# A change to a kernel

A Trainium2 kernel in raw Bass. Each change is traced through the code before it is run; then its result is given, and at the end why.

## The inputs

From the reference program:

~~~python
kernel_name = 'mk_decoder_postln_d1_seqx_r4_3c7790'
~~~

The reference program's inputs, by name, type and shape:

~~~text
x: float32 [4, 1024, 256]
ctx_768: float32 [4, 77, 192]
mask_BxS_bk0: bool [4, 1024]
L0_attn_Wqkv: float32 [768, 256]
L0_attn_Wout: float32 [256, 256]
L0_attn_Wpos: float32 [16, 4]
L0_attn_coeffs: float32 [4, 101]
L0_xattn_Wq: float32 [256, 256]
L0_xattn_Wkv: float32 [512, 192]
L0_ffn_Wg: float32 [8, 256]
L0_ffn_W1: float32 [8, 512, 256]
L0_ffn_b1: float32 [8, 512]
L0_ffn_A1: float32 [8, 16, 256]
L0_ffn_B1: float32 [8, 512, 16]
L0_ffn_W2: float32 [8, 256, 512]
L0_ffn_b2: float32 [8, 256]
L0_ffn_A2: float32 [8, 16, 512]
L0_ffn_B2: float32 [8, 256, 16]
L0_ffn_W3: float32 [8, 512, 256]
L0_ffn_b3: float32 [8, 512]
L0_ffn_A3: float32 [8, 16, 256]
L0_ffn_B3: float32 [8, 512, 16]
~~~

## The kernel

This version passes the check below. Parts that the changes do not touch are left out, as marked.

~~~python
import math
from contextlib import ExitStack
import numpy as np
import concourse.bass as bass
from concourse import mybir
F32 = mybir.dt.float32
BF16 = mybir.dt.bfloat16
I32 = mybir.dt.int32
U8 = mybir.dt.uint8
ALU = mybir.AluOpType
ACT = mybir.ActivationFunctionType
AXX = mybir.AxisListType.X
RMAX = bass.bass_isa.ReduceOp.max
P = 128
B, S, D = 4, 1024, 256
T = B * S
H, HD = 16, 16
KT = D // P
HG, HPG = 4, 4
SLOTS = 6
ROWS = SLOTS * HD
# ... lines 22 to 24 left out
CH = 512
NCH = T // CH
JT = S // P
IH = S // CH
STEPS = JT * IH
STRIP = S + (JT - 1) * P
# ... lines 31 to 34 left out
NK, CD = 77, 192
NKB = HPG * NK
TT = CH // P
NTT = T // P
E_, HID, R = 8, 512, 16
# ... lines 40 to 45 stand in the diff
RANKS = 2 * E_
LOW = 16
WSIZE = E_ * KT * HID
GROUPS = HPG - 1
def part_rows(stack, hg, b, row, n):
    return bass.AP(stack.tensor, (hg // 2) * ((NORM_ROW + 1) * 8 * T) + (hg % 2) * (4 * T) + b * S + row * 8 * T,
                   [[8 * T, n], [T, HPG], [1, S]])
def load_slots(eng, stack, rows, parts, hg, b, done):
    for slot, part in enumerate(parts):
        eng.dma_start(rows[slot * HD:(slot + 1) * HD, :, :], part_rows(stack, hg, b, part * HD, HD)).then_inc(done, 16)
def load_strips(eng, io, strips, hg, h=0, n=HPG):
    lines = bass.AP(io["line"].tensor, (hg * HPG + h) * 2 * S, [[1, P], [2 * S, n], [1, STRIP]])
    return eng.dma_start(strips[:, h:h + n, :], lines)
def load_factors(eng, io, factors, hg, h=0, n=2):
    lines = bass.AP(io["factor_line"].tensor, (hg * HPG + 2 + h) * 2 * S, [[1, P], [2 * S, n], [1, STRIP]])
    return eng.dma_start(factors[:, h:h + n, :], lines)
def load_queries(eng, io, sa, m):
    load_slots(eng, io["qstack"], sa["q"][m % 2], Q_PARTS, m // B, m % B, sa["loaded"][m % 2])
    eng.dma_start(sa["q"][m % 2][ROWS:ROWS + 1, :, :], part_rows(io["qstack"], m // B, m % B, NORM_ROW, 1)
# ... lines 65 to 70 stand in the diff
HEAD_LOADS = 16 * (2 * SLOTS + 2)
def attention_space(nc, ctx):
    def sb(name, shape, dt=F32):
# ... lines 74 to 82 stand in the diff
        "loaded": [sem(f"loaded{i}") for i in range(2)],
        "strips_loaded": [sem(f"strips_loaded{i}") for i in range(2)],
        "factors_loaded": [sem(f"factors_loaded{i}") for i in range(2)],
        "front_stored": sem("front_stored"), "keys_shifted": sem("keys_shifted"), "pv_done": sem("pv_done"),
        "o_copied": sem("o_copied"), "o_stored": [sem(f"o_stored{i}") for i in range(2)],
# ... lines 88 to 94 left out
def front(nc, io, cc, cs, sa, block):
    with ExitStack() as ctx:
        def sb(name, shape, dt=F32):
            return ctx.enter_context(nc.sbuf_tensor("qp_" + name, shape, dt))
        def sem(name):
            return ctx.enter_context(nc.semaphore("qp_" + name))
# ... lines 101 to 108 left out
        ones_row = sb("ones_row", [P, S], BF16)
# ... lines 110 to 114 left out
        onehot = sb("onehot", [RES, 2 * S])
        combined = sb("combined", [TAPS, H])
        table = sb("table", [RES, H])
        line = sb("line", [H, 2 * S])
# ... lines 119 to 136 left out
        column = [D, D + P, 0, P]
        use = {name: j for j, name in enumerate(SPARE)}
# ... lines 139 to 145 left out
        def _(sp):
# ... lines 147 to 154 left out
            def prefetch(c, u):
                if c == 3:
                    (load_queries, load_keys, load_values, strip_of(0))[u](sp, io, sa, 0)
                elif c == 4:
                    (strip_of(1), strip_of(2), strip_of(3), factor_of(0))[u](sp, io, sa, 0)
                elif c == 5:
                    if u == 0:
                        factor_of(1)(sp, io, sa, 0)
                    else:
                        (load_queries, load_keys, load_values)[u - 1](sp, io, sa, 1)
            def strip_of(h):
                def load(eng, io, sa, hg):
                    if h == 0:
                        eng.wait_ge(line_stored, 16)
                    load_strips(eng, io, sa["strips"], hg, h, 1).then_inc(sa["strips_loaded"][0], 16)
                return load
            def factor_of(h):
                def load(eng, io, sa, hg):
                    if h == 0:
                        eng.wait_ge(factor_stored, 16)
                    load_factors(eng, io, sa["factors"], hg, h, 1).then_inc(sa["factors_loaded"][0], 16)
                return load
            def store(c):
                for u in range(4):
                    dst = (io["kstack"] if u < 2 else io["qstack"])[u % 2]
                    for part, ready in ((0, hi_done), (1, mid_done), (2, lo_done)):
                        sp.wait_ge(ready, 4 * c + u + 1)
                        sp.dma_start(dst[part * P:(part + 1) * P, bass.ts(c, CH)],
                                     parts[u][:, part, :]).then_inc(unit_stored[u], 16)
# ... lines 184 to 207 left out
            sp.sem_inc(sa["front_stored"], 1)
        @block.tensor
        def _(pe):
# ... lines 211 to 253 left out
            def unit(c, u):
# ... lines 255 to 257 left out
                for k in range(KT):
                    last = nc.tensor.matmul(ps_u[u][:, :], w[:, k, column[u]:column[u] + P], x[c % 2][:, k, :],
# ... lines 260 to 342 left out
        def _(dve):
            nc.vector.memset(ones_row[ROWS:ROWS + 1, :], 1.0).then_inc(shift_set, 1)
# ... lines 345 to 441 left out
            for i in range(2):
                for h in range(HPG):
                    nc.vector.tensor_scalar(sa["k"][i][ROWS:ROWS + 1, h, :], ones_row[ROWS:ROWS + 1, :],
                                            k_top[ROWS:ROWS + 1, 3:4], None, ALU.mult).then_inc(sa["keys_shifted"], 1)
# ... lines 446 to 457 left out
NSTEP = HG * B * STEPS
def is_factor(s, half):
    return half == 1 and s % JT in BY_FACTOR
def factors_before(s):
    return s // JT * len(BY_FACTOR) + sum(j < s % JT for j in BY_FACTOR)
def sums_before(s, half):
    return 2 * s + half - factors_before(s)
def self_attention(nc, io, cc, sa, block):
    with ExitStack() as ctx:
        def sb(name, shape, dt=F32):
            return ctx.enter_context(nc.sbuf_tensor("sa_" + name, shape, dt))
        def sem(name):
            return ctx.enter_context(nc.semaphore("sa_" + name))
        RING, LAG = 4, 3
        q, k, v, loaded = sa["q"], sa["k"], sa["v"], sa["loaded"]
        strips_loaded, factors_loaded = sa["strips_loaded"], sa["factors_loaded"]
# ... lines 474 to 480 stand in the diff
        sum_scores, factor_scores, added, exp_done, factor_exp, weighted = (
            sem(n) for n in ("sum_scores", "factor_scores", "added", "exp_done", "factor_exp", "weighted"))
        emptied = sem("emptied")
        front_stored, keys_shifted, pv_done, o_copied, o_stored = (
            sa[n] for n in ("front_stored", "keys_shifted", "pv_done", "o_copied", "o_stored"))
        @block.sync
        def _(sp):
            def load(m):
                sp.wait_ge(pv_done, STEPS * (m - 1))
                load_queries(sp, io, sa, m)
                load_keys(sp, io, sa, m)
                load_values(sp, io, sa, m)
            def load_bias(hg):
                if hg >= 2:
                    sp.wait_ge(pv_done, B * STEPS * (hg - 1))
                load_strips(sp, io, strips[hg % 2], hg).then_inc(strips_loaded[hg % 2], 16)
                load_factors(sp, io, factors[hg % 2], hg).then_inc(factors_loaded[hg % 2], 16)
# ... lines 498 to 506 stand in the diff
                    b = column // IH
# ... lines 508 to 519 stand in the diff
        def _(pe):
            def scores(s):
                m, ih, jt = s // STEPS, (s // JT) % IH, s % JT
                if s % STEPS == 0:
# ... lines 524 to 539 left out
            def values(s):
                m, n, jt = s // STEPS, s // JT, s % JT
                if s == 0:
                    pe.wait_ge(emptied, 2)
                if jt == 0 and n >= 2:
                    pe.wait_ge(o_copied, n - 1)
                pe.wait_ge(exp_done, s + 1)
                if is_factor(s, 1):
                    pe.wait_ge(weighted, factors_before(s) + 1)
                for h in range(HPG):
                    last = nc.tensor.matmul(ps_o[n % 2][32 * h:32 * h + VW, :], v[m % 2][:, jt, VW * h:VW * (h + 1)],
                                            probs[s % RING][:, h, :], start=(jt == 0), stop=(jt == JT - 1))
                last.then_inc(pv_done, 1)
            pe.wait_ge(keys_shifted, 2 * HPG)
            for s in range(NSTEP + LAG):
                if s < NSTEP:
# ... lines 556 to 559 left out
        def _(dve):
# ... lines 561 to 563 left out
            def copy_out(n):
                dve.wait_ge(pv_done, JT * (n + 1))
                if n >= 2:
                    dve.wait_ge(o_stored[n % 2], 16 * (n // 2))
                nc.vector.tensor_copy(o_out[n % 2][:, :], ps_o[n % 2][:, :]).then_inc(o_copied, 1)
            for s in range(NSTEP):
                hg, ih, jt = s // (B * STEPS), (s // JT) % IH, s % JT
                c1 = STRIP - (ih * CH + (JT - 1 - jt) * P)
                if s % (B * STEPS) == 0:
                    dve.wait_ge(strips_loaded[hg % 2], (16 * HPG if hg % 2 == 0 else 16) + 16 * (hg // 2))
                if s >= RING:
                    dve.wait_ge(pv_done, s - RING + 1)
                for half in range(2):
                    if not is_factor(s, half):
                        dve.wait_ge(sum_scores, sums_before(s, half) + 1)
                        nc.vector.tensor_tensor(probs[s % RING][:, 2 * half:2 * half + 2, :],
                                                ps_sum[sums_before(s, half) % 2][:, :, :],
                                                strips[hg % 2][:, 2 * half:2 * half + 2, c1 - CH:c1][:, :, ::-1],
# ... lines 582 to 588 stand in the diff
            copy_out(NSTEP // JT - 1)
        @block.scalar
        def _(act):
            def exp_of_scores(s):
# ... lines 593 to 597 left out
            def exp_of_sums(s):
                heads = 2 if is_factor(s, 1) else HPG
                act.wait_ge(added, sums_before(s, 0) + heads // 2)
                nc.scalar.activation(probs[s % RING][:, 0:heads, :], probs[s % RING][:, 0:heads, :], ACT.Exp,
                                     scale=0.25).then_inc(exp_done, 1)
            act.wait_ge(front_stored, 1)
            for s in range(NSTEP + 1):
                if s < NSTEP and is_factor(s, 1):
# ... lines 606 to 609 left out
        def _(pool):
            pool.wait_ge(front_stored, 1)
            for s in range(NSTEP):
                hg, ih, jt = s // (B * STEPS), (s // JT) % IH, s % JT
                c1 = STRIP - (ih * CH + (JT - 1 - jt) * P)
                if s % (B * STEPS) == 0:
                    pool.wait_ge(factors_loaded[hg % 2], (32 if hg % 2 == 0 else 16) + 16 * (hg // 2))
                if is_factor(s, 1):
                    pool.wait_ge(factor_exp, factors_before(s) + 1)
                    nc.gpsimd.tensor_tensor(probs[s % RING][:, 2:4, :], probs[s % RING][:, 2:4, :],
                                            factors[hg % 2][:, :, c1 - CH:c1][:, :, ::-1], ALU.mult).then_inc(weighted, 1)
class CrossSpace:
    def __init__(self, arena):
        self.arena, self.used = arena, 0
    def take(self, rows, *shape):
        size = math.prod(shape)
        flat = self.arena[0:rows, self.used:self.used + size]
        self.used += size
        if len(shape) == 1:
            return flat
        names = "abc"[:len(shape)]
        sizes = dict(zip(names[1:], shape[1:]))
        return flat.rearrange("p (" + " ".join(names) + ") -> p " + " ".join(names), **sizes)
def cross_constants(nc, ctx):
    arena = ctx.enter_context(nc.sbuf_tensor("arena", [P, ARENA], F32))
    space = CrossSpace(arena)
    cc = {
# ... lines 637 to 642 left out
        "oc0": space.take(P, KT, CH), "recb0": space.take(P, KT, CH), "x10": space.take(P, TT, D),
        "flag": ctx.enter_context(nc.sbuf_tensor("flag", [P, 1], I32)),
        "w_loaded": ctx.enter_context(nc.semaphore("cross_w_loaded")),
        "den_loaded": ctx.enter_context(nc.semaphore("den_loaded")),
        "rec_done": ctx.enter_context(nc.semaphore("rec_done")),
        "rec_stored": ctx.enter_context(nc.semaphore("rec_stored")),
        "oc0_loaded": ctx.enter_context(nc.semaphore("oc0_loaded")),
        "x10_loaded": ctx.enter_context(nc.semaphore("x10_loaded")),
    }
    return cc
def cross_setup_space(nc, ctx):
    def sb(name, shape, dt=F32):
        return ctx.enter_context(nc.sbuf_tensor("cs_" + name, shape, dt))
# ... lines 656 to 672 left out
def den_rows(io, b):
    return bass.AP(io["oT"].tensor, HD * T + b * S, [[32 * T, H], [P, 8], [1, P]])
def rec_rows(io, b):
    return bass.AP(io["rec"].tensor, b * S, [[T, H], [P, 8], [1, P]])
def load_outputs(eng, io, oc, recb, n, done):
    tok = n * CH
    for k in range(KT):
        eng.dma_start(oc[:, k, :], bass.AP(io["oT"].tensor, tok + k * 2 * P * T,
                                           [[32 * T, 8], [T, HD], [1, CH]])).then_inc(done, 16)
        eng.dma_start(recb[:, k, :], bass.AP(io["rec"].tensor, tok + k * 8 * T,
                                             [[T, 8], [0, HD], [1, CH]])).then_inc(done, 16)
def load_residual(eng, io, x1, n, done):
    eng.dma_start(x1[:, :, :], io["x"][n * CH:(n + 1) * CH, :].rearrange("(t p) d -> p t d", p=P)).then_inc(done, 16)
# ... lines 686 to 698 left out
PAIRS = H // 2
# ... lines 700 to 702 left out
def misc_uses():
    order = [("project", 0, 0), ("project", 0, 1), ("x1T", 0, 0), ("x1T", 0, 1), ("q", 0, 0), ("q", 0, 1)]
    for n in range(NCH):
        after, before = n >= 1, n + 1 < NCH
# ... lines 707 to 715 left out
    return {use: i for i, use in enumerate(order)}
def low_pairs():
    return [(w, k, q, i) for w in range(2) for k in range(KT) for q in range(2) for i in range(2)]
def w2_pairs():
    return [(q, i, m) for q in range(2) for i in range(2) for m in range(2)]
def routing_space(nc, ctx):
    def sb(name, shape, dt=F32):
        return ctx.enter_context(nc.sbuf_tensor("ro_" + name, shape, dt))
# ... lines 724 to 741 left out
def load_routing_constants(eng, io, ro, done):
    for dst, name in ROUTING_CONSTANTS:
        eng.dma_start(ro[dst][:, :], io[name]).then_inc(done, 16)
def choose(nc, step, ro, c):
    t = slice(c * TT, (c + 1) * TT)
    logits, hot, before = ro["logits"][:, t, :], ro["hot"], ro["before"]
# ... lines 748 to 778 left out
def store_x2(eng, io, x2_all, c, done):
    eng.dma_start(io["y_sum"][c * CH:(c + 1) * CH, :].rearrange("(t p) d -> p t d", p=P),
# ... lines 781 to 799 left out
def tabulate(nc, release, step, ro, ps, scratch):
    space = CrossSpace(scratch)
    passed, part = space.take(P, NT, E_ - 1), space.take(P, NT, E_ - 1)
# ... lines 803 to 828 left out
    for n in range(4):
        step(nc.vector.tensor_tensor(part, passed, gaps[:, n, :].unsqueeze(1).to_broadcast([P, NT, E_ - 1]), ALU.mult))
        step(nc.vector.tensor_reduce(sums[n], part, AXX, ALU.add))
# ... lines 832 to 852 left out
def big_views(big):
    space = CrossSpace(big)
    return {"w1": space.take(P, E_, KT, HID), "w3": space.take(P, E_, KT, HID), "w2": space.take(P, E_, HID // P, D),
            "b13": space.take(P, E_, 2, HID)}
def cross_block(nc, io, cc, sa, ro, x2_all, big, stage, block):
    with ExitStack() as ctx:
        def sb(name, shape, dt=F32):
            return ctx.enter_context(nc.sbuf_tensor("cb_" + name, shape, dt))
        def sem(name):
            return ctx.enter_context(nc.semaphore("cb_" + name))
# ... lines 863 to 865 left out
        views = big_views(big)
        w13, w2, b13 = (views["w1"], views["w3"]), views["w2"], views["b13"]
        space = CrossSpace(big[:, 2 * WSIZE:])
        pT_rows = space.take(P, GROUPS * HPG, CH)
        pT, oT = pT_rows[0:NK, :, :], space.take(P, HG, CH)
        oc = [cc["oc0"], space.take(P, KT, CH)]
# ... lines 872 to 879 stand in the diff
        stats = [sb(f"stats{i}", [P, TT, 6]) for i in range(2)]
        moments = [sb(f"moments{i}", [P, TT, 4]) for i in range(2)]
        rstd = [sb(f"rstd{i}", [P, TT]) for i in range(2)]
        rstd_masked = [sb(f"rstd_masked{i}", [P, TT]) for i in range(2)]
# ... lines 884 to 888 left out
        ps_l = [ctx.enter_context(nc.psum_tensor(f"cb_l{i}", [P, 2, 512], F32)) for i in range(2)]
# ... lines 890 to 892 left out
        OH, OTOK, ATT = 0, HG, HG + TT
# ... lines 894 to 896 left out
        l_filled, exp_done = sem("l_filled"), sem("exp_done")
        o_loaded = [cc["oc0_loaded"], sem("o_loaded1")]
        x_loaded = [cc["x10_loaded"], sem("x_loaded1")]
        set_up, scaled, kept, masked = (sem(n) for n in ("set_up", "scaled", "kept", "masked"))
        dve_done, var_done, rstd_done, rstd_masked_done = (
# ... lines 902 to 908 stand in the diff
        chosen, placed, weighed, weights_exp = (ro[n] for n in ("chosen", "placed", "weighed", "weights_exp"))
        def bank(kind, n, part):
            return ps_misc[misc[kind, n, part] % 2]
        def wait_bank(eng, kind, n, part):
            use = misc[kind, n, part]
            if use >= 2:
                eng.wait_ge(misc_drained[use % 2], use // 2)
        def wait_filled(eng, kind, n, part):
            eng.wait_ge(misc_filled, misc[kind, n, part] + 1)
        def wait_drained(eng, kind, n, part):
            use = misc[kind, n, part]
            eng.wait_ge(misc_drained[use % 2], use // 2 + 1)
        def drained(kind, n, part):
            return misc_drained[misc[kind, n, part] % 2]
        @block.sync
        def _(sp):
            def load_bias(e):
# ... lines 926 to 933 stand in the diff
            load_outputs(sp, io, oc[1], recb[1], 1, o_loaded[1])
            load_residual(sp, io, x1[1], 1, x_loaded[1])
            load_routing_constants(sp, io, ro, consts_loaded)
            sp.dma_start(io["sorted"][2 * E_ * T:2 * E_ * T + 2 * P, :], io["dummies"]).then_inc(dummies_stored, 16)
# ... lines 938 to 942 left out
            sp.dma_start(rec_rows(io, B - 1), rec[:, B - 1, :]).then_inc(cc["rec_stored"], 16)
            for n in range(2, NCH):
                wait_filled(sp, "project", n - 2, 1)
                if n == 2 * (B - 1):
                    sp.wait_ge(cc["rec_stored"], 16 * B)
                load_outputs(sp, io, oc[n % 2], recb[n % 2], n, o_loaded[n % 2])
                sp.wait_ge(kept, TT * (n - 1))
                sp.wait_ge(masked, TT * (n - 1))
                load_residual(sp, io, x1[n % 2], n, x_loaded[n % 2])
# ... lines 952 to 955 left out
            sp.dma_start(f2, io["factors2"].rearrange("q p c -> p q c")).then_inc(f2_loaded, 16)
# ... lines 957 to 966 left out
            sp.wait_ge(l_filled, LOW + PAIRS * NCH)
# ... lines 968 to 977 left out
        def _(pe):
# ... lines 979 to 1005 left out
                    last.then_inc(misc_filled, 1)
            def logits_of(n, j):
                k, a, i = pair_heads(j)
# ... lines 1009 to 1016 stand in the diff
                                            qT[rows, k, :], start=True, stop=True)
                last.then_inc(l_filled, 1)
            def outputs(n, g):
# ... lines 1020 to 1026 stand in the diff
                    last = nc.tensor.matmul(ps_att[use % 2][32 * h:32 * h + 32, :], v_all[:, b, head * 32:head * 32 + 32],
                                            pT[:, slot + h, :], start=True, stop=True)
                last.then_inc(att_filled, 1)
            def turn_outputs(n, tiles):
                for i in range(2):
                    pe.wait_ge(att_drained[i], n * (ATT // 2) + HG // 2)
                for s in tiles:
                    use = OTOK + s
                    pe.wait_ge(att_drained[use % 2], n * (ATT // 2) + use // 2)
                    for g in range(HG):
                        last = nc.tensor.transpose(ps_att[use % 2][:, g * P:(g + 1) * P], oT[:, g, s * P:(s + 1) * P],
# ... lines 1038 to 1052 left out
                    for k in range(KT):
                        last = nc.tensor.matmul(bank("gate", n, 0)[:, t * E_:(t + 1) * E_], x2T[:, k, t * P:(t + 1) * P],
                                                wg[:, k, :], start=(k == 0), stop=(k == KT - 1))
                last.then_inc(misc_filled, 1)
# ... lines 1057 to 1065 stand in the diff
                                            start=True, stop=True)
                last.then_inc(l_filled, 1)
            def ranks(c):
                wait_bank(pe, "rank", c, 0)
                pe.wait_ge(chosen, c + 1)
                last = rank(nc, ro, bank("rank", c, 0), c)
                if c == NCH - 1:
                    last = count(nc, ro, bank("rank", c, 0))
                last.then_inc(misc_filled, 1)
            def low_rank2(u):
# ... lines 1076 to 1082 stand in the diff
                    for r in range(2):
                        rows = slice(32 * (2 * i + r), 32 * (2 * i + r) + 32)
                        a = (2 * m + mm) * P
                        last = nc.tensor.matmul(ps_l[u % 2][:, r, mm * D:(mm + 1) * D], f2[rows, q, a:a + P],
                                                f2[rows, q, 2 * D:3 * D], start=True, stop=True)
                last.then_inc(w2_filled, 1)
            pe.wait_ge(sa["o_copied"], NSTEP // JT - 1)
            project(0, 0)
            pe.wait_ge(sa["o_copied"], NSTEP // JT)
# ... lines 1092 to 1098 left out
            for u in range(12, LOW):
# ... lines 1100 to 1146 left out
        def _(act):
            def exponentials(n, j):
                k, a, i = pair_heads(j)
                use, head = LOW + PAIRS * n + j, 8 * k + 4 * i + a
                group = HG * n + head // HPG
                act.wait_ge(l_filled, use + 1)
                if group >= GROUPS:
                    freed = group - GROUPS
                    act.wait_ge(att_filled, ATT * (freed // HG) + OH + freed % HG + 1)
                first = HPG * (group % GROUPS) + head % HPG
                nc.scalar.activation(pT[:, first:first + 3:2, :], ps_l[use % 2][:NK, :, :], ACT.Exp,
                                     bias=neg_shift[:NK, 0:1], scale=HD ** -0.5).then_inc(exp_done, 1)
            def copy_low(u):
                w, k, q, i = low_pairs()[u]
                act.wait_ge(l_filled, u + 1)
                nc.scalar.activation(w13[w][:, 4 * q + 2 * i:4 * q + 2 * i + 2, k, :], ps_l[u % 2][:, :, :], ACT.Copy
                                     ).then_inc(exp_done, 1)
            def copy_w2(u):
# ... lines 1165 to 1168 left out
                nc.scalar.activation(w2[:, 4 * q + 2 * i:4 * q + 2 * i + 2, 2 * m:2 * m + 2, :].rearrange("p r m c -> p r (m c)"),
                                     ps_l[u % 2][:, :, :], ACT.Copy).then_inc(w2_copied, 1)
# ... lines 1171 to 1177 left out
            def copy_queries(n):
                if n >= 1:
                    act.wait_ge(l_filled, LOW + PAIRS * n)
# ... lines 1181 to 1184 left out
            def copy_outputs(n, g):
                use = OH + g
                act.wait_ge(att_filled, ATT * n + use + 1)
                nc.scalar.activation(oT[:, g, :], ps_att[use % 2][:, :], ACT.Copy).then_inc(att_drained[use % 2], 1)
            def copy_x2(n):
                for k in range(KT):
# ... lines 1191 to 1203 stand in the diff
                nc.scalar.activation(ro["e"][:, :], ro["gap"][:, :], ACT.Exp).then_inc(weights_exp, 1)
            for n in range(NCH):
                for j in range(8):
                    if n >= 1 and j == 0:
# ... lines 1208 to 1230 left out
        def _(dve):
# ... lines 1232 to 1260 left out
            def statistics1(n):
                for half in range(2):
                    wait_drained(dve, "project", n, half)
                for t in range(TT):
                    last = counted_step(nc.vector.bn_stats(stats[0][:, t, :], x1[n % 2][:, t, :]))
                return last
            def moments1(n, last):
                if n >= 1:
                    dve.wait_ge(kept, TT * n)
                moments_of_tiles(last, stats[0], moments[0], var_done)
# ... lines 1271 to 1322 left out
                wait_filled(dve, "rank", c, 0)
                find_places(nc, release if c + 1 < NCH else step, step, ro, bank("rank", c, 0), c).then_inc(placed, 1)
            def make_tables():
                def release(instruction):
# ... lines 1327 to 1336 stand in the diff
            nc.vector.memset(ro["before"][:, 0, :], 0.0)
            step(nc.vector.tensor_copy(x2_all[:, :, D], ro["tokens"][:, :]))
            dve.wait_ge(cc["rec_done"], B)
            for n in range(NCH):
# ... lines 1341 to 1356 left out
                if n + 1 < NCH:
                    last1 = statistics1(n + 1)
                if n >= 1:
                    normalise2(n - 1)
                if n + 1 < NCH:
                    moments1(n + 1, last1)
# ... lines 1363 to 1385 left out
        def _(pool):
# ... lines 1387 to 1390 left out
            def root1(n):
                pool.wait_ge(var_done, n + 1)
                nc.gpsimd.tensor_tensor(rstd[0][:, :], moments[0][:, :, 1], eps[:, :], ALU.add).then_inc(rstd_done, 1)
                pool.wait_ge(rstd_done, 2 * n + 1)
                nc.gpsimd.tensor_tensor(rstd[0][:, :], rstd[0][:, :], exponent[:, :], ALU.pow).then_inc(rstd_done, 1)
                pool.wait_ge(rstd_done, 2 * n + 2)
                nc.gpsimd.tensor_tensor(rstd_masked[0][:, :], rstd[0][:, :], mask[:, n * TT:(n + 1) * TT],
                                        ALU.mult).then_inc(rstd_masked_done, 1)
# ... lines 1399 to 1407 left out
            def scatter(c):
                pool.wait_ge(normed2, TT * (c + 1))
                pool.wait_ge(placed, c + 1)
                scatter_rows(nc, io, ro, x2_all, c, ro["scattered"])
# ... lines 1412 to 1418 stand in the diff
            def add_w2(q):
                pool.wait_ge(w2_copied, 4 * (q + 1))
                pool.dma_start(w2[:, 4 * q:4 * q + 4, :, :], io["w2T"][4 * q:4 * q + 4].rearrange("e (k p) c -> p e k c", p=P),
# ... lines 1422 to 1429 stand in the diff
                    root2(n - 1)
                if n + 1 < NCH:
                    root1(n + 1)
                    keep_x1(n + 1)
# ... lines 1434 to 1444 left out
def exact_attention(nc, io, cc, ro, x2_all, big, block):
    with ExitStack() as ctx:
        space = CrossSpace(big)
        logits = ro["logits"]
        def sem(name):
            return ctx.enter_context(nc.semaphore("ex_" + name))
# ... lines 1451 to 1455 left out
        oT_heads = io["oT"].rearrange("g (h r) t -> (g h) r t", r=32)
        def load_dens(eng, done):
            for n in range(NCH):
                eng.dma_start(den[n * H:(n + 1) * H, :], oT_heads[:, HD, n * CH:(n + 1) * CH]).then_inc(done, 16)
        def store_recs(eng, done):
            for n in range(NCH):
                eng.dma_start(io["rec"][:, n * CH:(n + 1) * CH], rec[n * H:(n + 1) * H, :]).then_inc(done, 16)
        SPLIT = 3
        q, k = (space.take(ROWS + SPLIT, HPG * S // 2).bitcast(BF16).rearrange("p (h s) -> p h s", h=HPG) for _ in range(2))
        v = space.take(P, JT, HPG * VW)
        work = space.take(P, HPG, CH)
        strips = space.take(P, HPG, STRIP)
        o_out = space.take(P, CH)
        peaks = space.take(P, HPG * JT)
        shift = space.take(HPG * JT, 2, P)
        shift_parts = space.take(HPG * JT, SPLIT * P // 2).bitcast(BF16).rearrange("p (n c) -> p n c", n=SPLIT)
        oc, recb, x1 = cc["oc0"], cc["recb0"], cc["x10"]
# ... lines 1473 to 1482 left out
        oT = work
# ... lines 1484 to 1493 left out
        ps_t = ctx.enter_context(nc.psum_tensor("ex_t", [HPG * JT, P], F32))
        (loaded, ones_set, logits_ready, logits_added, maxed, turned, shift_ready,
         shift_loaded, scores_ready, added, exp_done, pv_done, o_copied, o_stored, den_loaded, rec_done,
         rec_stored) = (sem(n) for n in (
             "loaded", "ones_set", "logits_ready", "logits_added", "maxed", "turned",
             "shift_ready", "shift_loaded", "scores_ready", "added", "exp_done", "pv_done", "o_copied", "o_stored",
             "den_loaded", "rec_done", "rec_stored"))
# ... lines 1501 to 1510 left out
        NM = HPG * JT
        x2T = xT
        @block.sync
        def _(sp):
            sp.wait_ge(ro["flag_set"], 1)
            needed = sp.value_load(flag[0:1, 0:1], min_val=0, max_val=1)
            with sp.If(needed > 0):
# ... lines 1518 to 1522 left out
                sp.dma_start(io["saved"], big[:, :]).then_inc(saved, 16)
                sp.wait_ge(saved, 16)
                sp.sem_inc(pv_done, 1)
                with sp.Fori(0, HG) as hg:
                    sp.wait_ge(pv_done, 1 + hg * (B * STEPS))
                    load_strips(sp, io, strips, hg).then_inc(strips_loaded, 16)
                    with sp.Fori(0, B) as b:
                        g = hg * B + b
                        sp.wait_ge(pv_done, 1 + g * STEPS)
                        load_slots(sp, io["qstack"], q, Q_PARTS, hg, b, loaded)
                        load_slots(sp, io["kstack"], k, K_PARTS, hg, b, loaded)
                        sp.dma_start(v[:, :, :], io["vpad"].rearrange("(b j p) (g c) -> b g p j c", j=JT, p=P, c=HPG * VW)[b, hg]
                                     ).then_inc(loaded, 16)
                        sp.wait_ge(shift_ready, g + 1)
                        for n in range(SPLIT):
                            sp.dma_start(q[ROWS + n:ROWS + n + 1, :, :].rearrange("p h s -> p (h s)"),
                                         shift_parts[:, n, :]).then_inc(shift_loaded, 16)
                        for ih in range(IH):
                            sp.wait_ge(o_copied, 1 + IH * g + ih + 1)
                            sp.dma_start(io["oT"][hg, :, bass.ds(b * S + ih * CH, CH)], o_out[:, :]).then_inc(o_stored, 16)
                sp.wait_ge(o_stored, 1 + 16 * IH * HG * B)
                load_dens(sp, den_loaded)
                sp.wait_ge(rec_done, 1)
                store_recs(sp, rec_stored)
                sp.wait_ge(rec_stored, 16 * NCH)
                with sp.Fori(0, NCH) as n:
                    sp.wait_ge(chunk_done, 1 + n)
                    load_outputs(sp, io, oc, recb, n, chunk_loaded)
# ... lines 1551 to 1555 left out
                sp.dma_start(big[:, :], io["saved"]).then_inc(saved, 16)
# ... lines 1557 to 1560 left out
        def _(pe):
            pe.wait_ge(ro["flag_set"], 1)
            needed = pe.value_load(flag[0:1, 0:1], min_val=0, max_val=1)
            with pe.If(needed > 0):
# ... lines 1565 to 1567 left out
                for free in (maxed, added, o_copied):
                    pe.sem_inc(free, 1)
                pe.wait_ge(ones_set, 1)
                with pe.Fori(0, HG * B) as g:
                    pe.wait_ge(loaded, 16 * (2 * SLOTS + 1) * g + 16 * (2 * SLOTS + 1))
                    for n in range(NM):
                        h, it = n // JT, n % JT
                        pe.wait_ge(maxed, 1 + NM * g + n)
                        if n == 0:
                            pe.wait_ge(added, 1 + 2 * STEPS * g)
                        for half in range(2):
                            last = nc.tensor.matmul(ps_s[0][:, half, :], q[0:ROWS, h, it * P:(it + 1) * P],
                                                    k[0:ROWS, h, half * CH:(half + 1) * CH], start=True, stop=True)
# ... lines 1581 to 1584 left out
                    for t in range(STEPS):
                        ih, jt = t // JT, t % JT
                        pe.wait_ge(pv_done, 1 + STEPS * g + t)
                        for h in range(HPG):
# ... lines 1589 to 1592 left out
                        pe.wait_ge(exp_done, STEPS * g + t + 1)
                        if jt == 0:
                            pe.wait_ge(o_copied, 1 + IH * g + ih)
                        for h in range(HPG):
                            last = nc.tensor.matmul(ps_o[ih][32 * h:32 * h + VW, :], v[:, jt, VW * h:VW * (h + 1)],
                                                    work[:, h, :], start=(jt == 0), stop=(jt == JT - 1))
                        last.then_inc(pv_done, 1)
                with pe.Fori(0, B) as b:
                    for c in range(2):
# ... lines 1602 to 1643 left out
                        for t in range(TT):
                            for g in range(HG):
                                last = nc.tensor.transpose(ps_s[t // 2][:, t % 2, g * P:(g + 1) * P],
                                                           oT[:, g, t * P:(t + 1) * P], ident[:, :])
# ... lines 1648 to 1672 left out
        def _(dve):
            dve.wait_ge(ro["flag_set"], 1)
            needed = dve.value_load(flag[0:1, 0:1], min_val=0, max_val=1)
            with dve.If(needed > 0):
# ... lines 1677 to 1679 left out
                for ih in range(IH):
                    nc.vector.memset(ps_o[ih][:, :], 0.0)
                nc.vector.memset(k[ROWS:ROWS + SPLIT, :, :], 1.0).then_inc(ones_set, 1)
                with dve.Fori(0, HG) as hg:
                    with dve.Fori(0, B) as b:
                        g = hg * B + b
                        dve.wait_ge(strips_loaded, 16 * hg + 16)
                        for n in range(NM):
                            h, it = n // JT, n % JT
                            dve.wait_ge(logits_ready, NM * g + n + 1)
                            c0 = (JT - 1 - it) * P
                            nc.vector.tensor_tensor(work[:, 0:2, :].rearrange("p a c -> p (a c)"),
                                                    ps_s[0][:, :, :].rearrange("p a c -> p (a c)"),
                                                    strips[:, h, STRIP - c0 - S:STRIP - c0][:, ::-1], ALU.add).then_inc(logits_added, 1)
# ... lines 1694 to 1710 left out
                        for t in range(STEPS):
                            ih, jt = t // JT, t % JT
                            c0 = ih * CH + (JT - 1 - jt) * P
                            for half in range(2):
                                dve.wait_ge(scores_ready, 2 * (STEPS * g + t) + half + 1)
# ... lines 1716 to 1830 left out
        def _(act):
            act.wait_ge(ro["flag_set"], 1)
            needed = act.value_load(flag[0:1, 0:1], min_val=0, max_val=1)
            with act.If(needed > 0):
                act.sem_inc(begun, 1)
                act.wait_ge(begun, 5)
                act.sem_inc(o_stored, 1)
                with act.Fori(0, HG * B) as g:
                    for t in range(STEPS):
                        act.wait_ge(added, 1 + 2 * (STEPS * g + t) + 2)
                        nc.scalar.activation(work[:, :, :], work[:, :, :], ACT.Exp, scale=0.25).then_inc(exp_done, 1)
                        if t % JT == JT - 1:
                            n = t // JT
                            act.wait_ge(pv_done, 1 + STEPS * g + t + 1)
                            act.wait_ge(o_stored, 1 + 16 * (IH * g + n))
                            nc.scalar.activation(o_out[:, :], ps_o[n][:, :], ACT.Copy).then_inc(o_copied, 1)
                with act.Fori(0, NCH) as n:
# ... lines 1848 to 1864 left out
                    for m in range(2):
                        last = nc.scalar.activation(oT[:, 2 * m:2 * m + 2, :], ps_s[m][:, :, :], ACT.Copy)
# ... lines 1867 to 1877 left out
def experts(nc, io, cc, ro, big, stage, block):
    with ExitStack() as ctx:
        def sb(name, shape, dt=F32):
            return ctx.enter_context(nc.sbuf_tensor("xp_" + name, shape, dt))
        def sem(name):
            return ctx.enter_context(nc.semaphore("xp_" + name))
# ... lines 1884 to 1886 left out
        views = big_views(big)
# ... lines 1888 to 1909 left out
        def pipeline(eng, head, body, tail):
# ... lines 1911 to 1946 left out
        def _(pe):
# ... lines 1948 to 1955 left out
            def hidden(s, parity):
# ... lines 1957 to 1960 left out
                for n, w in enumerate((w1, w3)):
# ... lines 1962 to 2063 left out
def last_stage(nc, io, block):
    with ExitStack() as ctx:
        def sb(name, shape, dt=F32):
            return ctx.enter_context(nc.sbuf_tensor("fi_" + name, shape, dt))
        def sem(name):
            return ctx.enter_context(nc.semaphore("fi_" + name))
# ... lines 2070 to 2142 left out
def decoder_layer(nc, io):
    def scratch(name, shape, dt=F32):
        io[name] = nc.dram_tensor(name, shape, dt).ap()
    scratch("line", [H, 2 * S])
    scratch("factor_line", [H, 2 * S])
# ... lines 2148 to 2150 left out
    scratch("oT", [HG, P, T])
    scratch("rec", [H, T])
    scratch("sorted", [2 * E_ * T + 2 * P, ROW], I32)
    scratch("saved", [P, 4 * WSIZE])
    scratch("y_sum", [T + 2 * P, D])
    io["out"] = io["out"].rearrange("b s d -> (b s) d")
    with ExitStack() as outer:
        cc = cross_constants(nc, outer)
        block = outer.enter_context(nc.Block())
        with ExitStack() as attention:
            sa = attention_space(nc, attention)
# ... lines 2162 to 2165 left out
        with ExitStack() as late:
# ... lines 2167 to 2171 left out
            with ExitStack() as inner:
                big = inner.enter_context(nc.sbuf_tensor("big", [P, 4 * WSIZE], F32))
# ... lines 2174 to 2234 left out
    arrays, io = {}, {}
    for name, a in {**laid_out(**{k: np.asarray(v) for k, v in inputs.items()}), **constants()}.items():
        arrays[name] = np.ascontiguousarray(a)
        io[name] = nc.dram_tensor(name, a.shape, mybir.dt.from_np(a.dtype), kind="ExternalInput").ap()
# ... lines 2239 to 2241 left out
~~~

## The check

Each version is built for the chip and then run in the instruction-level simulator with its race detector on. The run must end, and the outputs must be finite and agree with the reference within bounds. A version can fail by a data race, a semaphore race, a deadlock, NaN or inf, wrong values, a read of memory that it has not written, or a refusal by the build. The simulator fills memory that was never written with NaN and refuses most reads of bytes that still belong to an earlier tile.

## Change 1, to the kernel above

~~~diff
--- before.py
+++ after.py
@@ -40,6 +40,7 @@
 EPS = 1e-5
 CROSS_BOUND = 1.05 * HD ** -0.5 * D ** 0.5
 ARENA = 8800
+F13_AT = 4 * (CH // P) * (D + 2) - HPG * S
 NT = T * 2 // P + E_ - 1
 U32 = mybir.dt.uint32
 ROW = D + 2
@@ -65,6 +66,10 @@
                   ).then_inc(sa["loaded"][m % 2], 16)
 def load_keys(eng, io, sa, m):
     load_slots(eng, io["kstack"], sa["k"][m % 2], K_PARTS, m // B, m % B, sa["loaded"][m % 2])
+def store_output(eng, io, sa, n):
+    hg, column = n // (IH * B), n % (IH * B)
+    eng.wait_ge(sa["o_copied"], n + 1)
+    eng.dma_start(io["oT"][hg, :, column * CH:(column + 1) * CH], sa["o_out"][n % 2][:, :]).then_inc(sa["o_stored"][n % 2], 16)
 def load_values(eng, io, sa, m):
     rows = io["vpad"].rearrange("(b j p) (g c) -> b g p j c", j=JT, p=P, c=HPG * VW)
     eng.dma_start(sa["v"][m % 2][:, :, :], rows[m % B, m // B]).then_inc(sa["loaded"][m % 2], 16)
@@ -74,9 +79,17 @@
         return ctx.enter_context(nc.sbuf_tensor("sa_" + name, shape, dt))
     def sem(name):
         return ctx.enter_context(nc.semaphore("sa_" + name))
+    half = HPG * S // 2
+    pairs = {i: sb(f"qk{i}", [P, 2 * half]) for i in (1, 0)}
+    def rows_of(i, part):
+        flat = pairs[i][0:ROWS + 1, part * half:(part + 1) * half]
+        return flat.bitcast(BF16).rearrange("p (h s) -> p h s", h=HPG)
     return {
-        "q": [sb(f"q{i}", [ROWS + 1, HPG, S], BF16) for i in range(2)],
-        "k": [sb(f"k{i}", [ROWS + 1, HPG, S], BF16) for i in range(2)],
+        "q": [rows_of(i, 0) for i in range(2)],
+        "k": [rows_of(i, 1) for i in range(2)],
+        "f13": [pairs[0][:, F13_AT + n * 3 * KT * D:F13_AT + (n + 1) * 3 * KT * D].rearrange("p (q c) -> p q c", q=2)
+                for n in range(2)],
+        "f13_loaded": sem("f13_loaded"),
         "v": [sb(f"v{i}", [P, JT, HPG * VW]) for i in range(2)],
         "strips": sb("strips0", [P, HPG, STRIP]),
         "factors": sb("factors0", [P, 2, STRIP]),
@@ -474,7 +487,7 @@
         strips = [sa["strips"], sb("strips1", [P, HPG, STRIP])]
         factors = [sa["factors"], sb("factors1", [P, 2, STRIP])]
         probs = [sb(f"probs{i}", [P, HPG, CH]) for i in range(RING)]
-        o_out = [sb(f"o_out{i}", [P, CH]) for i in range(2)]
+        o_out = sa["o_out"] = [sb(f"o_out{i}", [P, CH]) for i in range(2)]
         ps_sum = [ctx.enter_context(nc.psum_tensor(f"sa_sum{i}", [P, 2, CH], F32)) for i in range(2)]
         ps_factor = ctx.enter_context(nc.psum_tensor("sa_factor", [P, 2, CH], F32))
         ps_o = [ctx.enter_context(nc.psum_tensor(f"sa_o{i}", [P, CH], F32)) for i in range(2)]
@@ -498,9 +511,11 @@
             sp.wait_ge(keys_shifted, 2 * HPG)
             load_bias(1)
             for n in range(NSTEP // JT):
-                sp.wait_ge(o_copied, n + 1)
                 hg, column = n // (IH * B), n % (IH * B)
-                sp.dma_start(io["oT"][hg, :, column * CH:(column + 1) * CH], o_out[n % 2][:, :]).then_inc(o_stored[n % 2], 16)
+                store_output(sp, io, sa, n)
+                if n == NSTEP // JT - 1 - IH:
+                    for w, name in enumerate(("factors1", "factors3")):
+                        sp.dma_start(sa["f13"][w], io[name].rearrange("q p c -> p q c")).then_inc(sa["f13_loaded"], 16)
                 if n % IH == IH - 1 and n // IH + 2 < HG * B:
                     load(n // IH + 2)
                 if hg == HG - 1 and n % IH == IH - 1 and column // IH < B - 1:
@@ -508,12 +523,12 @@
                     for i in range(2):
                         sp.wait_ge(o_stored[i], 16 * (n + 1) // 2)
                     sp.dma_start(cc["den"][:, b, :], den_rows(io, b)).then_inc(cc["den_loaded"], 16)
+                    if b == 1:
+                        sp.wait_ge(cc["rec_stored"], 16)
+                        load_outputs(sp, io, cc["oc0"], cc["recb0"], 0, cc["oc0_loaded"])
+                        load_residual(sp, io, cc["x10"], 0, cc["x10_loaded"])
                     sp.wait_ge(cc["rec_done"], b + 1)
                     sp.dma_start(rec_rows(io, b), cc["rec"][:, b, :]).then_inc(cc["rec_stored"], 16)
-                if n == NSTEP // JT - 2:
-                    sp.wait_ge(cc["rec_stored"], 16 * (B - 1))
-                    load_outputs(sp, io, cc["oc0"], cc["recb0"], 0, cc["oc0_loaded"])
-                    load_residual(sp, io, cc["x10"], 0, cc["x10_loaded"])
                 if n % (IH * B) == IH * B - 1 and hg + 2 < HG:
                     load_bias(hg + 2)
         @block.tensor
@@ -582,7 +597,7 @@
                                                 ALU.add).then_inc(added, 1)
                 if jt == 3 and s > JT:
                     copy_out(s // JT - 1)
-                if hg == HG - 1 and s % STEPS == STEPS - 3 and s // STEPS % B >= 1:
+                if hg == HG - 1 and s % STEPS == JT + 2 and s // STEPS % B >= 1:
                     b = s // STEPS % B - 1
                     dve.wait_ge(cc["den_loaded"], 16 * (b + 1))
                     nc.vector.reciprocal(cc["rec"][:, b, :], cc["den"][:, b, :]).then_inc(cc["rec_done"], 1)
@@ -872,8 +887,7 @@
         recb = [cc["recb0"], space.take(P, KT, CH)]
         x1 = [cc["x10"], space.take(P, TT, D)]
         x1m, xT, qT, x2, x2T = (space.take(P, *shape) for shape in ((TT, D), (KT, CH), (KT, CH), (TT, D), (KT, CH)))
-        f13 = [big[:, 2 * WSIZE + 3 * n * KT * D:2 * WSIZE + 3 * (n + 1) * KT * D].rearrange("p (q c) -> p q c", q=2)
-               for n in range(2)]
+        f13 = sa["f13"]
         late = CrossSpace(cc["late"])
         f2, scratch = late.take(P, 2, 3 * D), late.take(P, 6 * D)
         dinv = den[:, :, :].rearrange("p b (t h) -> p (b t) h", h=H)
@@ -902,7 +916,7 @@
             sem(n) for n in ("dve_done", "var_done", "rstd_done", "rstd_masked_done"))
         var2_done, rstd2_done, normed2, verdict = (
             sem(n) for n in ("var2_done", "rstd2_done", "normed2", "verdict"))
-        consts_loaded, f13_loaded, f2_loaded = (sem(n) for n in ("consts_loaded", "f13_loaded", "f2_loaded"))
+        consts_loaded, f2_loaded, low_copied = (sem(n) for n in ("consts_loaded", "f2_loaded", "low_copied"))
         w2_filled, b13_loaded, dummies_stored = (
             sem(n) for n in ("w2_filled", "b13_loaded", "dummies_stored"))
         w2_copied = ro["w2_copied"]
@@ -926,8 +940,6 @@
                 sp.dma_start(b13[:, e, :, :].rearrange("p a c -> p (a c)"),
                              bass.AP(io["b13"].tensor, e * 2 * HID, [[0, P], [1, 2 * HID]])).then_inc(b13_loaded, 16)
             sp.wait_ge(sa["pv_done"], NSTEP)
-            for n, name in enumerate(("factors1", "factors3")):
-                sp.dma_start(f13[n], io[name].rearrange("q p c -> p q c")).then_inc(f13_loaded, 16)
             for i in range(2):
                 sp.wait_ge(sa["o_stored"][i], 16 * NSTEP // JT // 2)
             sp.dma_start(den[:, B - 1, :], den_rows(io, B - 1)).then_inc(cc["den_loaded"], 16)
@@ -1009,8 +1021,10 @@
                 use, b = LOW + PAIRS * n + j, n // 2
                 if j % 4 == 0:
                     wait_drained(pe, "q", n, k)
-                if use >= 2:
-                    pe.wait_ge(exp_done, use - 1)
+                if n == 0 and j < 2:
+                    pe.wait_ge((exp_done, low_copied)[j], LOW // 2)
+                else:
+                    pe.wait_ge(exp_done, LOW // 2 + PAIRS * n + j - 1)
                 for h in range(2):
                     rows = slice(32 * (2 * i + h), 32 * (2 * i + h) + 32)
                     last = nc.tensor.matmul(ps_l[use % 2][:NK, h, :], k_pad[rows, k, a, b * NK:(b + 1) * NK],
@@ -1020,7 +1034,7 @@
                 b, use = n // 2, OH + g
                 if n + use // 2 >= 1:
                     pe.wait_ge(att_drained[use % 2], n * (ATT // 2) + use // 2)
-                pe.wait_ge(exp_done, LOW + PAIRS * n + 4 * (g // 2) + 2 + g % 2 + 1)
+                pe.wait_ge(exp_done, LOW // 2 + PAIRS * n + 4 * (g // 2) + 2 + g % 2 + 1)
                 slot = HPG * ((HG * n + g) % GROUPS)
                 for h in range(HPG):
                     head = HPG * g + h
@@ -1057,9 +1071,9 @@
             def low_rank(u):
                 w, k, q, i = low_pairs()[u]
                 if u == 0:
-                    pe.wait_ge(f13_loaded, 32)
+                    pe.wait_ge(sa["f13_loaded"], 32)
                 if u >= 2:
-                    pe.wait_ge(exp_done, u - 1)
+                    pe.wait_ge((exp_done, low_copied)[u % 2], u // 2)
                 for r in range(2):
                     rows = slice(32 * (2 * i + r), 32 * (2 * i + r) + 32)
                     last = nc.tensor.matmul(ps_l[u % 2][:, r, :], f13[w][rows, q, k * P:(k + 1) * P], f13[w][rows, q, D:3 * D],
@@ -1076,7 +1090,7 @@
                 q, i, m = w2_pairs()[u]
                 if u == 0:
                     pe.wait_ge(f2_loaded, 16)
-                    pe.wait_ge(exp_done, LOW + PAIRS * NCH)
+                    pe.wait_ge(exp_done, LOW // 2 + PAIRS * NCH)
                 if u >= 2:
                     pe.wait_ge(w2_copied, u - 1)
                 for mm in range(2):
@@ -1191,13 +1205,14 @@
                     wait_filled(act, "x2T", n, k)
                     nc.scalar.activation(x2T[:, k, :], bank("x2T", n, k)[:, :], ACT.Copy
                                          ).then_inc(drained("x2T", n, k), 1)
-            for u in range(10):
+            for u in range(0, 10, 2):
                 copy_low(u)
+            for i in range(2):
+                act.wait_ge(sa["o_stored"][i], 16 * NSTEP // JT // 2)
             copy_x1(0)
             copy_low(10)
-            copy_low(11)
             copy_queries(0)
-            for u in range(12, LOW):
+            for u in range(12, LOW, 2):
                 copy_low(u)
             def exp_gap(c):
                 act.wait_ge(weighed, c + 1)
@@ -1327,10 +1342,24 @@
                     instruction.then_inc(drained("rank", NCH - 1, 0), 1)
                     wait_drained(dve, "rank", NCH - 1, 0)
                 tabulate(nc, release, step, ro, bank("rank", NCH - 1, 0), scratch)
+            def copy_low(u):
+                w, k, q, i = low_pairs()[u]
+                dve.wait_ge(l_filled, u + 1)
+                nc.vector.tensor_copy(w13[w][:, 4 * q + 2 * i:4 * q + 2 * i + 2, k, :], ps_l[u % 2][:, :, :]
+                                      ).then_inc(low_copied, 1)
             add_projection(0, 0)
             add_projection(0, 1)
-            moments1(0, statistics1(0))
+            copy_low(1)
+            last1 = statistics1(0)
+            copy_low(3)
+            moments1(0, last1)
+            copy_low(5)
+            copy_low(7)
+            for i in range(2):
+                dve.wait_ge(sa["o_stored"][i], 16 * NSTEP // JT // 2)
             normalise_masked(0)
+            for u in range(9, LOW, 2):
+                copy_low(u)
             dve.wait_ge(cc["den_loaded"], 16 * B)
             nc.vector.reciprocal(rec[:, B - 1, :], den[:, B - 1, :]).then_inc(cc["rec_done"], 1)
             dve.wait_ge(consts_loaded, 16 * len(ROUTING_CONSTANTS))
@@ -1412,7 +1441,8 @@
             def add_w13(n):
                 w, q = n // 2, n % 2
                 if n == 0:
-                    pool.wait_ge(exp_done, LOW)
+                    pool.wait_ge(exp_done, LOW // 2)
+                    pool.wait_ge(low_copied, LOW // 2)
                 pool.dma_start(w13[w][:, 4 * q:4 * q + 4, :, :],
                                io[("w1T", "w3T")[w]][4 * q:4 * q + 4].rearrange("e (k p) c -> p e k c", p=P), accum_op=ALU.add
                                ).then_inc(ro["w13_added"], 16)
@@ -1422,8 +1452,8 @@
                                accum_op=ALU.add).then_inc(ro["w2_added"], 16)
             scale(0)
             pool.wait_ge(set_up, 1)
+            root1(0)
             scale(1)
-            root1(0)
             keep_x1(0)
             for n in range(NCH):
                 if n >= 1:
~~~

### Trace

1. Hunks in order.
   - `F13_AT` added: 4·4·258 − 4·1024 = 32.
   - `store_output` factors out the oT store.
   - q and k become bf16 views of `sa_qk1` and `sa_qk0`; `f13` becomes a view of `pairs[0]`; semaphore `f13_loaded` moves to `sa`.
   - `o_out` is also put in `sa`.
   - SP: factors are loaded at n = 29; oc0/recb0/x10 loads move from n = 30 to the b == 1 block, behind `rec_stored` 16 instead of 48.
   - DVE: reciprocal moves to step JT + 2.
   - Cross block: f13 and its load leave; `low_copied` added; PE waits recounted.
   - ACT copies even u, DVE odd u; both wait on `o_stored`.
   - Pool: `add_w13` waits on both counts; `root1(0)` goes before `scale(1)`.

2. Sizes of the pair tensors. `half` = 4·1024/2 = 2048 fp32 columns, bitcast to 4096 bf16 = [97, 4, 1024]. q0 is columns 0..2047, k0 2048..4095. Each f13 takes 3·2·256 = 1536 columns: 32..1567 and 1568..3103, inside 4096. Two 16 KiB tensors replace four of 8 KiB, so the total is the same.

3. Does the early f13 DMA overwrite live q0/k0? NSTEP = 256, NSTEP//JT = 32, so it issues at n = 29 after `store_output` waits `o_copied` 30. That copy waited for `pv_done` 240, hence scores up to s = 239 are finished, which is all of m = 14. m = 15 uses slot 1, and no m = 16 load exists. The slot is dead.

4. Who overwrites f13 before the low-rank matmuls read it? The attention space is given back and late tensors lie there. If x2_all starts where qk1 started, f13 begins at 4096 + 32 = 4128 = 4·1032, chunk 4 of x2_all. The placement lines are left out. The visible early writer is `tensor_copy(x2_all[:, :, D], ...)` over all tiles. DVE reaches it only after `copy_low(15)`, which waits `l_filled` 16, so all 16 `low_rank` calls have read f13. Chunk 4 data comes later still. On the printed lines this is ordered.

5. Recount of the copies. ACT makes u = 0,2,4,6,8,10,12,14: 8 on `exp_done`. DVE makes 1,3,5,7 and 9..15: 8 on `low_copied`. PE `low_rank(2)` waits `exp_done` 1 (copy 0), `low_rank(3)` waits `low_copied` 1 (copy 1), `low_rank(15)` waits `low_copied` 7 (copy 13). Scores n = 0: j = 0 waits `exp_done` 8 (copy 14), j = 1 waits `low_copied` 8, j = 2 waits 9 = exponential 0. n = 1, j = 0 waits 15 = exponential 6, the prior user of bank pair 0. Final: 8 + 64 for `low_rank2`. Pool `add_w13` waits 8 and 8. All match, and each semaphore has one incrementing engine.

6. Could the split deadlock? DVE does copies 1, 3, 5, 7, then `normalise_masked(0)`, then 9. `low_rank(9)` needs `low_copied` 4, met by 1..7; `low_rank(11)` needs 5, met after normalisation. Normalisation needs `root1(0)`, which Pool runs before `scale(1)` and which needs `var_done` from `moments1`. ACT keeps its former order of even copies, `copy_x1`, `copy_queries`. The `o_stored` waits of 256 rest on stores SP issued in attention. No cycle is visible; PE's exact interleave is left out.

7. DVE and ACT reading PSUM at once: each `ps_l` tensor is 2·512 fp32, two banks; even u uses one tensor and odd u the other, so the two engines are in different banks. Both write fp32 to SBUF slices of different u.

8. Reciprocal timing. b = 0: SP at n = 25 needs `o_copied` 26, made by `copy_out(25)` at s = 211; reciprocal at s = 208 + 10 = 218. b = 1: copy at 227, reciprocal at 234. b = 2: copy at 243, reciprocal at 250. Each den load is issuable before its reciprocal, so no hang.

9. The moved chunk 0 load. At n = 27, b = 1, SP waits `rec_stored` 16; the only store issued so far is b = 0 at n = 25. Chunk 0 reads rec tokens 0..511 of b = 0, and oT columns whose stores are covered by `o_stored` ≥ 16·28/2 = 224. This load is covered.

10. What did the removed wait also cover? The removed line was `sp.wait_ge(cc["rec_stored"], 16 * (B - 1))`, that is 48: the stores of rec for b = 0, 1 and 2. Now b = 1 is stored at n = 27 after the new wait, and b = 2 at n = 29. In the cross block SP issues `load_outputs(... n ...)` for n = 2..7. The chunk n = 2 load reads `io["rec"]` from token 1024, which is b = 1; n = 4 reads b = 2. The only printed wait there is `if n == 2 * (B - 1): sp.wait_ge(cc["rec_stored"], 16 * B)`, at n = 6.

11. Does something else order those? `wait_filled("project", n - 2, 1)` for n = 2 depends on chunk 0 being projected, which depends on recb0 and so on `rec_stored` 16 only. `rec_done` counts the DVE reciprocal, not the store. `o_stored` and `den_loaded` belong to other DMAs. The store of b = 1 and the load of chunk 2 both issue from SP, but the Trainium skill's DMA page says two DMAs on the same engine or queue are not ordered and that the reader must wait on the first DMA's completion semaphore. So DRAM rec rows for b = 1 (chunks 2, 3) and b = 2 (chunks 4, 5) are written and read with no ordering wait. Lines 938-942 are left out; the printed lines supply no such wait.

12. Remaining: `add_w13` and the `root1` order are sound, since `root1(0)` touches only rstd tensors and stays behind `set_up`.

13. Weighing. Placement of f13, counts and deadlock order hold on the printed lines. The lost coverage of `rec_stored` 32 and 48 leaves a DRAM write-then-read pair unordered on every schedule, although by time the stores likely land long before, so values would be right. The forecast is a race report on `rec`, the doubt being the five unprinted SP lines.

Verdict before the run: it fails with a data race (chance of passing: 27 in 100).

### Result

The version passed the check. It also gave the right result on a Trainium2 chip.

## Why change 1 passed

A near version failed with a data race:

~~~text
RaceCondition: Single-core race (core 0)
WRITE(big) without proper synchronization with prior op READ(sa_o_out0) that updates sa_o_stored0 to 256, but this WRITE only waited on sa_o_stored0 >= 240. The prior op is SDMA packets on HWDGE queue of SP (qSPDynamicHW) engines 0,1,2,3,4,5,6,7,8,9,10,11,12,13,14,15 (#434 on engine 0).
Prior Instruction I-1605 :  SP DMACopy wait:S[sa_o_copied]>=31 out=[dt.float32@oT_set+1575936:[[4096, 128], [1, 512]]] in=[dt.float32@sa_o_out0_set:[[512, 128], [1, 512]]] queue=qSPDynamicHW mode=Copy oob_is_err=True cce_op=AluOpType.bypass single_packet=False ant_dge_precooked=True  update:S[sa_o_stored0]+=16
[cut]
~~~

From that version to this one:

~~~diff
--- before.py
+++ after.py
@@ -1208,4 +1208,6 @@
             for u in range(0, 10, 2):
                 copy_low(u)
+            for i in range(2):
+                act.wait_ge(sa["o_stored"][i], 16 * NSTEP // JT // 2)
             copy_x1(0)
             copy_low(10)
@@ -1354,4 +1356,6 @@
             copy_low(5)
             copy_low(7)
+            for i in range(2):
+                dve.wait_ge(sa["o_stored"][i], 16 * NSTEP // JT // 2)
             normalise_masked(0)
             for u in range(9, LOW, 2):
~~~

The change issues the `f13` DMAs at n = 29, before the stores of n = 30 and 31. In the starting kernel they followed those stores on SP's queue. The Trainium skill's DMA page says a later descriptor's completion on one engine and queue shows that earlier ones have finished reading. `f13_loaded` 32, passed on through PE, therefore likely covered the last reads of `o_out`. The move drops that cover. The chunk 0 loads moved as well, from just after store n = 30 to n = 27, so `oc0_loaded` and `x10_loaded` no longer cover the read of store n = 30 either.

The message shows the gap. I-1605 waits `sa_o_copied` >= 31, so it is store n = 30, the sixteenth on slot 0, raising `sa_o_stored0` to 256. The WRITE to `big` knew only 240, the value `copy_out(30)` waits for (16·15). The added `wait_ge(sa["o_stored"][i], 16 * NSTEP // JT // 2)` is 256 for both slots. It stands before `copy_x1(0)` on ACT and `normalise_masked(0)` on DVE. Which instruction wrote is not printed.

The weaker `rec_stored` wait also holds. SP waits `o_stored` 256 before loading later chunks, and stores n = 30 and 31 follow the `rec` stores of b = 1 and 2. The DMA page says a semaphore increment lands only after every earlier write from that SDMA engine. The message shows the oT store on all 16 engines. This likely also satisfied the checker.

The trace in hindsight. Step 11 went wrong: "`o_stored` and `den_loaded` belong to other DMAs". It assumed that a semaphore vouches only for its own DMA. The DMA page makes the increment a strongly ordered write, behind all earlier writes of that engine. The `rec` stores of b = 1 and 2 are issued at n = 27 and 29, before the oT stores of n = 30 and 31, and SP prints `sp.wait_ge(sa["o_stored"][i], 16 * NSTEP // JT // 2)` before the loads of chunks 2 to 5. Step 10's "only printed wait there" looked only inside the loop and passed over that wait. Step 11's "the printed lines supply no such wait" and step 13's "unordered on every schedule" are therefore false.

The rule step 11 cited denies order from queue placement alone; here a full completion count was waited for.

Step 6 treated the new `o_stored` waits only as a deadlock risk. It never asked what they guard, nor what the old positions of the `f13` and chunk 0 loads had ordered, so the real hazard was not visited. The moved DMA and the two added waits were printed. The recounts in steps 5 and 8 stand. Step 12's "touches only rstd tensors" is true of the writes of `root1(0)` only: it also reads `moments[0]`, `eps`, `exponent` and `mask`.

To carry over. When a DMA is moved ahead of others on its queue, list which buffers its completion used to release and find the new wait for each. Before calling a dropped wait a race, check whether a later DMA's full count on the same queue and the same 16 engines already covers the earlier writes.
